# A change to a kernel

A Trainium2 kernel in raw Bass. Each change is traced through the code before it is run; then its result is given, and at the end why.

## The inputs

From the reference program:

~~~python
kernel_name = 'mk_conv_seq_d4_conv_nchw1024_r4_b827c9'
~~~

The reference program's inputs, by name, type and shape:

~~~text
x: float32 [1, 256, 32, 32]
L0_conv_mask: float32 [1, 4, 8, 8]
L0_conv_w1: float32 [64, 64, 1, 1]
L0_conv_w2: float32 [64, 16, 3, 3]
L0_conv_w3: float32 [256, 16, 1, 1]
L1_conv_w1: float32 [64, 256, 1, 1]
L1_conv_gn1_scale: float32 [64]
L1_conv_gn1_bias: float32 [64]
L1_conv_w_off: float32 [27, 64, 3, 3]
L1_conv_b_off: float32 [27]
L1_conv_w2: float32 [64, 64, 3, 3]
L1_conv_gn2_scale: float32 [64]
L1_conv_gn2_bias: float32 [64]
L1_conv_w3: float32 [256, 64, 1, 1]
L1_conv_gn3_scale: float32 [256]
L1_conv_gn3_bias: float32 [256]
L2_conv_w1: float32 [64, 256, 1, 1]
L2_conv_b1: float32 [64]
L2_conv_w_off: float32 [18, 64, 3, 3]
L2_conv_b_off: float32 [18]
L2_conv_w2: float32 [64, 64, 3, 3]
L2_conv_b2: float32 [64]
L2_conv_w3: float32 [256, 64, 1, 1]
L2_conv_b3: float32 [256]
L3_conv_theta_w: float32 [16, 256]
L3_conv_theta_b: float32 [16]
L3_conv_phi_w: float32 [16, 256]
L3_conv_phi_b: float32 [16]
L3_conv_g_w: float32 [16, 256]
L3_conv_g_b: float32 [16]
L3_conv_w_w: float32 [256, 16]
L3_conv_w_b: float32 [256]
L3_conv_bn_gamma: float32 [256]
L3_conv_bn_beta: float32 [256]
~~~

## The kernel

This version passes the check below.

~~~python
from contextlib import ExitStack
import concourse.bass as bass
from concourse import mybir
F32 = mybir.dt.float32
F32R = mybir.dt.float32r
I32 = mybir.dt.int32
ALU = mybir.AluOpType
ACT = mybir.ActivationFunctionType
P = 128
C = 256
CT = C // P
H = W = 32
N = H * W
HALF = N // 2
TILES = N // P
ROWS = P // W
HID = 64
TAPS = 9
TAPSETS = 6
DENSE = 2
GTAPS = TAPS - DENSE
PAIRS = GTAPS // 2
CHUNKS = DENSE * TILES
PARTS = [(0, 4), (4, GTAPS)]
UNITS = len(PARTS) * TILES
LAG = 3
BESIDE = [0, 0, 0, 1, 1, 1, 1, 2, 1, 2, 1, 1, 2, 1, 2, 0]
PREPARE = [(-1, -1, 0), (3, 4, 5)]
HRING = 3
SRING = 4
CORNERS = 4
PATCH = CORNERS * HID
PW = W + 2
GROUPS0 = 4
G0 = HID // GROUPS0
D = 16
EPS = 1e-5
MAGIC = 1.5 * 2.0 ** 23
SLOT = 32
RUN = N // P
RING = 5
TPAD = H
FIRST = [("w1c", CT * G0), ("w1m", CT * GROUPS0), ("mask", 64), ("w2c", TAPSETS * G0),
         ("w2m", GROUPS0), ("w3c", HID), ("w3m", GROUPS0), ("ident", P)]
SECOND = [("g2", P), ("g8", P), ("base", 3 * TILES * TAPS), ("dbase", 3 * CHUNKS), ("sel", 3 * DENSE),
          ("b1w1", CT * HID), ("b1off", TAPS * 27), ("b1boff", 27), ("b1w2", (PAIRS + 1) * HID), ("b1wd", DENSE * HID), ("b1w3", C),
          ("gn1s", 1), ("gn1b", 1), ("gn2s", 1), ("gn2b", 1), ("gn3s", CT), ("gn3b", CT),
          ("b2w1", CT * HID), ("b2off", TAPS * 18), ("b2boff", 18), ("b2w2", (PAIRS + 1) * HID), ("b2wd", DENSE * HID), ("b2w3", C),
          ("b2b1", 1), ("b2b2", 1), ("b2b3", CT),
          ("pgw", CT * 2 * D), ("pgb", 2 * D), ("thw", CT * D), ("thb", 1), ("www", C),
          ("bns", CT), ("bnb", CT)]
B_C1 = 0
B_OM = 2
B_ST = [4, 2]
B_W4 = 3
B_OFF = 4
B_V = 0
B_D = 5
D_BANKS = 3
B_C3 = 4
def width(fields):
    return sum(n for _, n in fields)
def conv_chain(nc, x_in, first_in, second_in, wb_in, grid_in, out):
    with ExitStack() as ctx:
        def sb(name, shape, dt=F32):
            return ctx.enter_context(nc.sbuf_tensor(name, shape, dt))
        def sem(name):
            return ctx.enter_context(nc.semaphore(name))
        x0 = sb("x0", [P, CT, N])
        x1 = sb("x1", [P, CT, N])
        x2 = sb("x2", [P, CT, N])
        x3 = x1
        yo = x0
        first = sb("first", [P, width(FIRST)])
        second = sb("second", [P, width(SECOND)])
        fld = {}
        for tile, fields in ((first, FIRST), (second, SECOND)):
            at = 0
            for name, n in fields:
                fld[name] = tile[:, at:at + n]
                at += n
        ident = fld["ident"]
        mask_x = sb("mask_x", [P, 8, W])
        mask = sb("mask", [P, N])
        w1bd = sb("w1bd", [P, CT, 2, GROUPS0, G0])
        w2bd = sb("w2bd", [P, TAPSETS, GROUPS0, G0])
        w3bd = sb("w3bd", [HID, GROUPS0, HID])
        pad = sb("pad", [P, PW, PW])
        feat = sb("feat", [HID, N + RUN])
        split = sb("split", [P, PW, PW], F32R)
        offw = [sb(f"offw{b}", [P, TAPS, 4, SLOT], F32R) for b in range(2)]
        om_sb = sb("om_sb", [2 * SLOT + 2, N])
        m0 = sb("m0", [P, N])
        hid = 3 * [sb("hid", [HID, N])]
        feat_t = sb("feat_t", [P, RUN + 1, HID])
        bias_pos = [sb(f"bias_pos{b}", [P, 3, TILES, TAPS]) for b in range(2)]
        pos = sb("pos", [P, 3, TILES * TAPS])
        low = sb("low", [P, 2, TILES * TAPS])
        row_y = sb("row_y", [P, TILES * TAPS])
        dist = sb("dist", [P, 2, TILES * TAPS])
        absd = sb("absd", [P, 2, 2, TILES * TAPS])
        hat = sb("hat", [P, 2, 2, TILES * TAPS])
        sig = sb("sig", [P, TILES * TAPS])
        hat_m = sb("hat_m", [P, 2, TILES * TAPS])
        idx = [sb(f"idx{b}", [P, TILES * TAPS], I32) for b in range(2)]
        G = sb("G", [P, RING, GTAPS, PATCH])
        GW = sb("GW", [P, CORNERS, GTAPS, HID])
        GA = sb("GA", [P, 2, 2, GTAPS, HID])
        dbias = [sb(f"dbias{b}", [P, 3, DENSE, TILES]) for b in range(2)]
        sel = sb("sel", [2 * SLOT + 2, DENSE, 3, P])
        V = sb("V", [P, TILES, DENSE, HID])
        near_x = sb("near_x", [P, N])
        hat_x = sb("hat_x", [P, DENSE, N])
        mod_x = m0
        pos_y = sb("pos_y", [P, DENSE, N])
        near_y = sb("near_y", [P, 2, N])
        hat_y_own = sb("hat_y", [P, 2, N])
        hat_y = [hat_y_own[:, 0], hat_y_own[:, 1],
                 pad[:].rearrange("p y x -> p (y x)")[:, 0:N]]
        S_own = sb("S", [P, SRING - 1, N])
        S = [S_own[:, n] for n in range(SRING - 1)] + [mask[:]]
        sT = sb("sT", [P, 2, PAIRS + 1, P])
        st = sb("st", [P, CT, 2, 6])
        mv = sb("mv", [P, CT, 2])
        gm = sb("gm", [P, CT, 2])
        var = sb("var", [P, CT])
        rstd = sb("rstd", [P, CT])
        sc = sb("sc", [P, CT])
        nb = sb("nb", [P, CT])
        zeros = sb("zeros", [TPAD, P])
        half_neg = sb("half_neg", [P, CT])
        pg = sb("pg", [P, TILES, 2 * D])
        th = sb("th", [2 * D, N])
        mt = sb("mt", [D, D])
        at_w = sb("at_w", [D + 1, C])
        ps = ctx.enter_context(nc.psum_tensor("ps", [P, 8, 512], F32))
        table = [nc.dram_tensor(f"table{b}", (TPAD + N, PATCH), F32, kind="Internal").ap()
                 for b in range(2)]
        s_first, s_second, s_wb = sem("s_first"), sem("s_second"), sem("s_wb")
        s_x = [sem(f"s_x{t}") for t in range(CT)]
        s_zero = sem("s_zero")
        s_const = sem("s_const")
        s_mask = sem("s_mask")
        s_wbd = sem("s_wbd")
        s_d = sem("s_d")
        s_c1 = [sem(f"s_c1_{b}") for b in range(3)]
        s_pad = [sem(f"s_pad{b}") for b in range(3)]
        s_hi = [sem(f"s_hi{b}") for b in range(3)]
        s_lo = [sem(f"s_lo{b}") for b in range(3)]
        s_bpos = sem("s_bpos")
        s_offw = sem("s_offw")
        s_omA = sem("s_omA")
        s_omc = sem("s_omc")
        s_c2 = [sem(f"s_c2_{b}") for b in range(3)]
        s_hid = [sem(f"s_hid{b}") for b in range(3)]
        s_c3 = [sem(f"s_c3_{b}") for b in range(3)]
        s_t = [sem(f"s_t{b}") for b in range(3)]
        s_xa = [sem(f"s_xa{b}") for b in range(3)]
        s_xd = [sem(f"s_xd{b}") for b in range(3)]
        s_mv = sem("s_mv")
        s_gm = sem("s_gm")
        s_var = sem("s_var")
        s_pow = sem("s_pow")
        s_sb = sem("s_sb")
        s_tr = sem("s_tr")
        s_om = sem("s_om")
        s_ftA, s_ftD = sem("s_ftA"), sem("s_ftD")
        s_tab = [sem(f"s_tab{b}") for b in range(2)]
        s_pos, s_idx, s_dist, s_abs = sem("s_pos"), sem("s_idx"), sem("s_dist"), sem("s_abs")
        s_hat, s_sig, s_w4 = sem("s_hat"), sem("s_sig"), sem("s_w4")
        s_gather = [[[sem(f"s_gather{b}_{t}_{part}") for part in range(len(PARTS))]
                     for t in range(TILES)] for b in range(2)]
        s_gw = sem("s_gw")
        s_ga = sem("s_ga")
        s_grid = sem("s_grid")
        s_sel = sem("s_sel")
        s_dbias = sem("s_dbias")
        s_V = sem("s_V")
        s_full = [sem(f"s_full{n}") for n in range(D_BANKS)]
        s_free = [sem(f"s_free{n}") for n in range(D_BANKS)]
        s_nx = sem("s_nx")
        s_hx = sem("s_hx")
        s_hxm = sem("s_hxm")
        s_ny = sem("s_ny")
        s_hy = sem("s_hy")
        s_S = sem("s_S")
        s_dense = sem("s_dense")
        s_st = sem("s_st")
        s_sT = sem("s_sT")
        s_pgm, s_pg = sem("s_pgm"), sem("s_pg")
        s_thm, s_th = sem("s_thm"), sem("s_th")
        s_mtm, s_mt, s_atm, s_at = sem("s_mtm"), sem("s_mt"), sem("s_atm"), sem("s_at")
        s_wy, s_fin, s_yo, s_out = sem("s_wy"), sem("s_fin"), sem("s_yo"), sem("s_out")
        block = ctx.enter_context(nc.Block())
        def half(ap, h):
            return ap[:, h * HALF:(h + 1) * HALF]
        def interior(h, upper):
            p0, r0 = (HID, 0) if upper else (0, 1)
            r0 += h * H // 2
            return pad[p0:p0 + HID, r0:r0 + H // 2, 1:1 + W]
        def half_rows(h):
            return slice(1 + h * H // 2, 1 + (h + 1) * H // 2)
        def as_rows(ap):
            return ap.rearrange("p (y x) -> p y x", x=W)
        def quarter(m, h):
            return ps[:, B_C3 + 2 * m + h, :]
        def chunks_at(u):
            return range(sum(BESIDE[:u]), sum(BESIDE[:u + 1]))
        def prepared_at(u, b):
            return [(i, axis) for i in range(DENSE) for axis in range(3 - b)
                    if PREPARE[i][axis] == u]
        QUARTERS = [(h, m) for h in range(2) for m in range(CT)]
        order = [(b, i, axis, h) for b in range(2) for i in range(DENSE)
                 for axis in range(3 - b) for h in range(2)]
        def turn(*which):
            return order.index(which) % D_BANKS, order.index(which) // D_BANKS
        def table_view(tab, row, side):
            return tab[row:row + N, side * P:(side + 1) * P].rearrange("(p j) e -> p j e", j=RUN)
        def table_source():
            ap = feat_t[:, 0:RUN, :]
            return bass.AP(ap.tensor, ap.offset, [list(ap.ap[0]), [HID, RUN], [1, 2 * HID]])
        @block.sync
        def _(sp):
            sp.dma_start(first[:], first_in).then_inc(s_first, 16)
            sp.dma_start(x0[:, 1, :], x_in[1]).then_inc(s_x[1], 16)
            sp.dma_start(second[:], second_in).then_inc(s_second, 16)
            sp.dma_start(at_w[D:D + 1, :], wb_in).then_inc(s_wb, 16)
            sp.dma_start(om_sb[2 * SLOT:, :], grid_in).then_inc(s_grid, 16)
            sp.wait_ge(s_zero, 1)
            for b in range(2):
                sp.dma_start(table[b][0:TPAD, 0:P], zeros[:]).then_inc(s_tab[b], 16)
                sp.dma_start(table[b][N:N + TPAD, P:PATCH], zeros[:]).then_inc(s_tab[b], 16)
            for b in range(2):
                sp.wait_ge(s_ftA, b + 1)
                sp.wait_ge(s_ftD, b + 1)
                sp.dma_start(table_view(table[b], TPAD, 0), table_source()).then_inc(s_tab[b], 16)
            for q, (h, m) in enumerate(QUARTERS):
                if q % 2 == 0:
                    sp.wait_ge(s_yo, q + 1)
                    sp.dma_start(half(out[m], h), half(yo[:, m, :], h)).then_inc(s_out, 16)
            sp.wait_ge(s_out, 16 * len(QUARTERS))
        @block.gpsimd
        def _(pool):
            pool.memset(zeros[:], 0.0).then_inc(s_zero, 1)
            pool.memset(pad[:], 0.0).then_inc(s_const, 1)
            pool.memset(split[:].bitcast(F32), 0.0).then_inc(s_const, 1)
            for b in range(2):
                pool.memset(offw[b][:].bitcast(F32), 0.0).then_inc(s_const, 1)
            pool.memset(feat[:, N:], 0.0).then_inc(s_const, 1)
            pool.memset(half_neg[:], -0.5).then_inc(s_const, 1)
            pool.memset(th[:], 1.0).then_inc(s_const, 1)
            pool.wait_ge(s_first, 16)
            m8 = fld["mask"].rearrange("p (y x) -> p y x", x=8)
            pool.tensor_copy(mask_x[:].rearrange("p y (x r) -> p (y x) r", r=4),
                             fld["mask"][:, :, None].to_broadcast([P, 64, 4])).then_inc(s_mask, 1)
            pool.wait_ge(s_mask, 1)
            pool.tensor_copy(mask[:].rearrange("p (y r x) -> p y r x", r=4, x=W),
                             mask_x[:, :, None, :].to_broadcast([P, 8, 4, W])).then_inc(s_mask, 1)
            def power(norm, p, m):
                pool.wait_ge(s_var, norm)
                pool.tensor_tensor(rstd[0:p, 0:m], var[0:p, 0:m], half_neg[0:p, 0:m],
                                   ALU.pow).then_inc(s_pow, 1)
            def gathers(b):
                pool.wait_ge(s_tab[b], 64)
                for t in range(TILES):
                    done = b * TILES + t
                    if t % (TILES // 2) == 0:
                        pool.wait_ge(s_idx, 2 * b + t // (TILES // 2) + 1)
                    if done >= RING:
                        pool.wait_ge(s_gw, len(PARTS) * (done - RING + 1))
                    for k in range(GTAPS):
                        n = t * TAPS + k
                        pool.indirect_dma_start(
                            out=G[:, done % RING, k, :], out_offset=None, in_=table[b],
                            in_offset=bass.IndirectOffsetOnAxis(ap=idx[b][:, n:n + 1], axis=0),
                        ).then_inc(s_gather[b][t][int(k >= PARTS[1][0])], 16)
            power(1, HID, 1)
            gathers(0)
            power(2, HID, 1)
            power(3, P, CT)
            gathers(1)
            power(4, P, CT)
        @block.vector
        def _(dve):
            steps = [0]
            def then(ins):
                steps[0] += 1
                ins.then_inc(s_d, 1)
                dve.wait_ge(s_d, steps[0])
            def channel_stats(norm, p, m):
                for i in range(m):
                    then(dve.bn_aggr(mv[0:p, i, :], st[0:p, i, :, :].rearrange("p a b -> p (a b)")))
                for i in range(m):
                    ins = dve.scalar_tensor_tensor(out=mv[0:p, i, 1:2], in0=mv[0:p, i, 0:1],
                                                   scalar=mv[0:p, i, 0:1], in1=mv[0:p, i, 1:2],
                                                   op0=ALU.mult, op1=ALU.add)
                    ins.then_inc(s_mv, 1) if i == m - 1 else then(ins)
            def scale_bias(norm, p, m, stats, gamma, beta):
                dve.wait_ge(s_pow, norm)
                then(dve.tensor_tensor(sc[0:p, 0:m], rstd[0:p, 0:m], gamma, ALU.mult))
                then(dve.tensor_tensor(nb[0:p, 0:m], stats, sc[0:p, 0:m], ALU.mult))
                dve.tensor_tensor(nb[0:p, 0:m], beta, nb[0:p, 0:m], ALU.subtract).then_inc(s_sb, 1)
                dve.wait_ge(s_sb, norm)
            def group_norm(norm, p, m, gamma, beta):
                dve.wait_ge(s_gm, norm)
                then(dve.tensor_copy(gm[0:p, 0:m, :],
                                     ps[0:p, B_OM, 0:2 * m].rearrange("p (m s) -> p m s", s=2)))
                then(dve.tensor_tensor(var[0:p, 0:m], gm[0:p, 0:m, 0], gm[0:p, 0:m, 0], ALU.mult))
                then(dve.tensor_tensor(var[0:p, 0:m], gm[0:p, 0:m, 1], var[0:p, 0:m], ALU.subtract))
                dve.tensor_scalar(var[0:p, 0:m], var[0:p, 0:m], EPS, None, ALU.add).then_inc(s_var, 1)
                scale_bias(norm, p, m, gm[0:p, 0:m, 0], gamma, beta)
            dve.wait_ge(s_first, 16)
            w1c = fld["w1c"].rearrange("p (t o) -> p t o", t=CT)
            w1m = fld["w1m"].rearrange("p (t g) -> p t g", t=CT)
            for twice in range(2):
                dve.tensor_tensor(w1bd[:, :, twice],
                                  w1c[:, :, None, :].to_broadcast([P, CT, GROUPS0, G0]),
                                  w1m[:, :, :, None].to_broadcast([P, CT, GROUPS0, G0]),
                                  ALU.mult).then_inc(s_wbd, 1)
            w2c = fld["w2c"].rearrange("p (t o) -> p t o", t=TAPSETS)
            dve.tensor_tensor(w2bd[:], w2c[:, :, None, :].to_broadcast([P, TAPSETS, GROUPS0, G0]),
                              fld["w2m"][:, None, :, None].to_broadcast([P, TAPSETS, GROUPS0, G0]),
                              ALU.mult).then_inc(s_wbd, 1)
            dve.tensor_tensor(w3bd[:], fld["w3c"][0:HID, None, :].to_broadcast([HID, GROUPS0, HID]),
                              fld["w3m"][0:HID, :, None].to_broadcast([HID, GROUPS0, HID]),
                              ALU.mult).then_inc(s_wbd, 1)
            dve.wait_ge(s_mask, 2)
            dve.wait_ge(s_const, 7)
            for h in range(2):
                dve.wait_ge(s_c1[0], h + 1)
                then(dve.tensor_tensor(half(m0, h), ps[:, B_C1 + h, :], half(mask, h), ALU.mult))
                for upper in range(2):
                    p0 = HID * upper
                    dve.scalar_tensor_tensor(out=interior(h, upper),
                                             in0=as_rows(half(m0[p0:p0 + HID], h)), scalar=0.0,
                                             in1=as_rows(half(mask[p0:p0 + HID], h)),
                                             op0=ALU.max, op1=ALU.mult).then_inc(s_pad[0], 1)
            dve.wait_ge(s_second, 16)
            base = fld["base"].rearrange("p (a t k) -> p a t k", a=3, k=TAPS)
            dve.tensor_copy(sel[:].rearrange("p d a q -> p (d a) q"),
                            fld["sel"][0:2 * SLOT + 2, :, None]
                            .to_broadcast([2 * SLOT + 2, 3 * DENSE, P])).then_inc(s_sel, 1)
            dbase = fld["dbase"].rearrange("p (a d t) -> p a d t", a=3, d=DENSE)
            for b in range(2):
                bo = fld[f"b{b + 1}boff"].rearrange("p (a k) -> p a k", k=TAPS)
                dve.tensor_tensor(dbias[b][:, 0:3 - b], dbase[:, 0:3 - b],
                                  bo[:, 0:3 - b, GTAPS:, None].to_broadcast([P, 3 - b, DENSE, TILES]),
                                  ALU.add).then_inc(s_dbias, 1)
                n = (3 - b) * TAPS
                for a in range(3 - b):
                    dve.tensor_tensor(bias_pos[b][:, a], base[:, a],
                                      bo[:, a, None, :].to_broadcast([P, TILES, TAPS]),
                                      ALU.add).then_inc(s_bpos, 1)
                w = fld[f"b{b + 1}off"].rearrange("p (t o) -> p t o", o=n)
                then(dve.tensor_copy(offw[b][:, :, 0, 0:n], w))
                dve.tensor_tensor(offw[b][:, :, 1, 0:n], w, offw[b][:, :, 0, 0:n].bitcast(F32),
                                  ALU.subtract).then_inc(s_offw, 1)
            for h in range(2):
                dve.wait_ge(s_c2[0], h + 1)
                dve.scalar_tensor_tensor(out=half(hid[0], h), in0=ps[0:HID, B_OM + h, :], scalar=0.0,
                                         in1=half(mask[0:HID], h), op0=ALU.max,
                                         op1=ALU.mult).then_inc(s_hid[0], 1)
            for q, (h, m) in enumerate(QUARTERS):
                if m:
                    dve.wait_ge(s_c3[0], q + 1)
                    dve.tensor_scalar(half(x1[:, m, :], h), quarter(m, h), 0.0, None,
                                      ALU.max).then_inc(s_xd[0], 1)
            def split_image(b):
                for h in range(2):
                    rows = slice(1 + h * H // 2, 1 + (h + 1) * H // 2)
                    src = as_rows(half(feat, h))
                    dve.wait_ge(s_pad[b], h + 1)
                    hi = split[0:HID, rows, 1:1 + W]
                    dve.tensor_copy(hi, src).then_inc(s_hi[b], 1)
                    dve.wait_ge(s_hi[b], h + 1)
                    dve.tensor_tensor(split[HID:P, rows, 1:1 + W], src, hi.bitcast(F32),
                                      ALU.subtract).then_inc(s_lo[b], 1)
            def sampling(b):
                axes = 3 - b
                dve.wait_ge(s_tr, b + 1)
                dve.tensor_copy(feat_t[:, RUN, :], ps[:, B_C1 + 1, 0:HID]).then_inc(s_ftD, 1)
                if b:
                    dve.wait_ge(s_w4, 1)
                if not b:
                    dve.wait_ge(s_bpos, 5)
                for h in range(2):
                    om = (ps[:, B_OM + h, 0:TILES * SLOT]
                          .rearrange("p (t s o) -> p t s o", s=2, o=SLOT))
                    tiles = slice(h * TILES // 2, (h + 1) * TILES // 2)
                    n = slice(h * TILES // 2 * TAPS, (h + 1) * TILES // 2 * TAPS)
                    dve.wait_ge(s_om, 2 * b + h + 1)
                    out_pos = pos[:, 0:axes, n].rearrange("p a (t k) -> p t a k", k=TAPS)
                    for part, other in enumerate((bias_pos[b][:, 0:axes, tiles]
                                                  .rearrange("p a t k -> p t a k"), out_pos)):
                        dve.tensor_tensor(
                            out_pos,
                            om[:, :, part, 0:axes * TAPS].rearrange("p t (a k) -> p t a k", k=TAPS),
                            other, ALU.add).then_inc(s_pos, 1)
                        dve.wait_ge(s_pos, 4 * b + 2 * h + part + 1)
                    then(dve.tensor_scalar(low[:, :, n], pos[:, 0:2, n], -0.5, 0.0, ALU.add, ALU.max))
                    then(dve.tensor_scalar(low[:, :, n], low[:, :, n], MAGIC, MAGIC + W - 2,
                                           ALU.add, ALU.min))
                    then(dve.tensor_scalar(row_y[:, n], low[:, 1, n], MAGIC - TPAD // W, float(W),
                                           ALU.subtract, ALU.mult))
                    dve.scalar_tensor_tensor(out=idx[b][:, n], in0=low[:, 0, n], scalar=MAGIC,
                                             in1=row_y[:, n], op0=ALU.subtract,
                                             op1=ALU.add).then_inc(s_idx, 1)
                dve.scalar_tensor_tensor(out=dist[:], in0=low[:], scalar=MAGIC, in1=pos[:, 0:2],
                                         op0=ALU.subtract, op1=ALU.subtract).then_inc(s_dist, 1)
                dve.wait_ge(s_hat, b + 1)
                hy = hat[:, :, 1, :]
                if b == 0:
                    dve.wait_ge(s_sig, 1)
                    then(dve.tensor_tensor(hat_m[:], hat[:, :, 1, :],
                                           sig[:, None, :].to_broadcast([P, 2, TILES * TAPS]), ALU.mult))
                    hy = hat_m[:]
                w4 = ps[:, B_W4, 0:TILES * TAPS * CORNERS].rearrange("p (n y x) -> p n y x", x=2, y=2)
                hx = hat[:, :, 0, :]
                dve.tensor_tensor(
                    w4, hx.rearrange("p r n -> p n r")[:, :, None, :].to_broadcast([P, TILES * TAPS, 2, 2]),
                    hy.rearrange("p r n -> p n r")[:, :, :, None].to_broadcast([P, TILES * TAPS, 2, 2]),
                    ALU.mult).then_inc(s_w4, 1)
                dve.wait_ge(s_w4, b + 1)
            def modulate(i):
                dve.wait_ge(s_hx, i + 1)
                for h in range(2):
                    n, count = turn(0, i, 2, h)
                    dve.wait_ge(s_free[n], count + 1)
                dve.tensor_tensor(hat_x[:, i], hat_x[:, i], mod_x[:], ALU.mult).then_inc(s_hxm, 1)
                dve.wait_ge(s_hxm, i + 1)
            def positions_y(b, u):
                for i, axis in prepared_at(u, b):
                    if axis == 1:
                        for h in range(2):
                            n, count = turn(b, i, 1, h)
                            dve.wait_ge(s_full[n], count + 1)
                            dve.tensor_copy(half(pos_y[:, i], h), ps[:, B_D + n, :]).then_inc(s_free[n], 1)
            def weigh(b):
                positions_y(b, -1)
                for h in range(2):
                    dve.wait_ge(s_V, 2 * b + h + 1)
                    dve.tensor_copy(half(V[:].rearrange("p t d e -> p (t d e)"), h),
                                    ps[:, B_V + h, :])
                for u in range(UNITS):
                    for c in chunks_at(u + 1):
                        cd = b * CHUNKS + c
                        if c % TILES == 0:
                            if b == 0:
                                modulate(c // TILES)
                            else:
                                dve.wait_ge(s_hx, DENSE + c // TILES + 1)
                        dve.wait_ge(s_hy, cd + 1)
                        if cd >= SRING:
                            dve.wait_ge(s_dense, cd - SRING + 1)
                        dve.tensor_tensor(S[cd % SRING], hat_y[cd % HRING], hat_x[:, c // TILES],
                                          ALU.mult).then_inc(s_S, 1)
                    t, part = divmod(u, len(PARTS))
                    k0, k1 = PARTS[part]
                    done = b * UNITS + u
                    w = ps[:, B_W4, (t * TAPS + k0) * CORNERS:(t * TAPS + k1) * CORNERS]
                    dve.wait_ge(s_gather[b][t][part], 16 * (k1 - k0))
                    if done >= 2:
                        dve.wait_ge(s_ga, done - 1)
                    dve.tensor_tensor(
                        GW[:, :, k0:k1].rearrange("p c k e -> p k c e"),
                        G[:, (b * TILES + t) % RING, k0:k1].rearrange("p k (c e) -> p k c e", e=HID),
                        w.rearrange("p (k c) -> p k c", c=CORNERS)[:, :, :, None]
                        .to_broadcast([P, k1 - k0, CORNERS, HID]), ALU.mult).then_inc(s_gw, 1)
                    dve.wait_ge(s_gw, done + 1)
                    if done >= 4:
                        dve.wait_ge(s_st, done - 3)
                    dve.tensor_tensor(GA[:, t % 2, :, k0:k1], GW[:, 0:2, k0:k1], GW[:, 2:4, k0:k1],
                                      ALU.add).then_inc(s_ga, 1)
                    positions_y(b, u)
            for h in range(2):
                dve.wait_ge(s_c1[1], h + 1)
                then(dve.bn_stats(st[0:HID, 0, h, :], ps[0:HID, B_C1 + h, :]))
            channel_stats(1, HID, 1)
            group_norm(1, HID, 1, fld["gn1s"][0:HID], fld["gn1b"][0:HID])
            split_image(1)
            sampling(0)
            weigh(0)
            for h in range(2):
                dve.wait_ge(s_c2[1], h + 1)
                then(dve.bn_stats(st[0:HID, 0, h, :], ps[0:HID, B_C1 + h, :]))
            channel_stats(2, HID, 1)
            group_norm(2, HID, 1, fld["gn2s"][0:HID], fld["gn2b"][0:HID])
            for q, (h, m) in enumerate(QUARTERS):
                dve.wait_ge(s_c3[1], q + 1)
                then(dve.bn_stats(st[:, m, h, :], quarter(m, h)))
            channel_stats(3, P, CT)
            group_norm(3, P, CT, fld["gn3s"], fld["gn3b"])
            for h, m in QUARTERS:
                dve.scalar_tensor_tensor(out=half(x2[:, m, :], h), in0=quarter(m, h),
                                         scalar=sc[:, m:m + 1], in1=half(x1[:, m, :], h),
                                         op0=ALU.mult, op1=ALU.add).then_inc(s_t[1], 1)
            split_image(2)
            sampling(1)
            weigh(1)
            for q, (h, m) in enumerate(QUARTERS):
                if m:
                    dve.wait_ge(s_c3[2], q + 1)
                    dve.tensor_scalar(half(x3[:, m, :], h), quarter(m, h), fld["b2b3"][:, m:m + 1], 0.0,
                                      ALU.add, ALU.max).then_inc(s_xd[2], 1)
            dve.wait_ge(s_pgm, 1)
            dve.tensor_tensor(pg[:], ps[:, B_OM, 0:TILES * 2 * D].rearrange("p (t e) -> p t e", e=2 * D),
                              fld["pgb"][:, None, :].to_broadcast([P, TILES, 2 * D]),
                              ALU.add).then_inc(s_pg, 1)
            dve.wait_ge(s_mtm, 1)
            dve.tensor_scalar(mt[:], ps[0:D, B_W4, 0:D], 1.0 / N, None, ALU.mult).then_inc(s_mt, 1)
            dve.wait_ge(s_atm, 1)
            dve.tensor_copy(at_w[0:D, :], ps[0:D, B_W4, 0:C]).then_inc(s_at, 1)
            for q, (h, m) in enumerate(QUARTERS):
                dve.wait_ge(s_wy, q + 1)
                then(dve.bn_stats(st[:, m, h, :], quarter(m, h)))
            for m in range(CT):
                then(dve.bn_aggr(mv[:, m, :], st[:, m, :, :].rearrange("p a b -> p (a b)")))
            dve.tensor_scalar(var[:], mv[:, :, 1], EPS, None, ALU.add).then_inc(s_var, 1)
            scale_bias(4, P, CT, mv[:, :, 0], fld["bns"], fld["bnb"])
            for q, (h, m) in enumerate(QUARTERS):
                dve.wait_ge(s_fin, q + 1)
                dve.tensor_tensor(half(yo[:, m, :], h), half(yo[:, m, :], h), half(x3[:, m, :], h),
                                  ALU.add).then_inc(s_yo, 1)
        @block.scalar
        def _(act):
            act.dma_start(x0[:, 0, :], x_in[0]).then_inc(s_x[0], 16)
            for q, (h, m) in enumerate(QUARTERS):
                if not m:
                    act.wait_ge(s_c3[0], q + 1)
                    act.activation(half(x1[:, m, :], h), quarter(m, h), ACT.Relu).then_inc(s_xa[0], 1)
            def features(b, scale, bias):
                for h in range(2):
                    act.activation(half(feat, h), ps[0:HID, B_C1 + h, :], ACT.Relu,
                                   scale=scale, bias=bias).then_inc(s_pad[b], 1)
            def sampling(b):
                act.wait_ge(s_tr, b + 1)
                act.activation(feat_t[:, 0:RUN, :], ps[:, B_C1, :].rearrange("p (j e) -> p j e", e=HID),
                               ACT.Copy).then_inc(s_ftA, 1)
                act.wait_ge(s_ftA, b + 1)
                act.wait_ge(s_ftD, b + 1)
                act.dma_start(table_view(table[b], 0, 1), table_source()).then_inc(s_tab[b], 16)
                for h in range(2):
                    act.wait_ge(s_omc, 2 * b + h + 1)
                    act.activation(half(om_sb[0:2 * SLOT], h), ps[0:2 * SLOT, B_OFF + h, :],
                                   ACT.Copy).then_inc(s_omA, 1)
                if b == 0:
                    act.wait_ge(s_pos, 4)
                    act.activation(sig[:], pos[:, 2], ACT.Sigmoid).then_inc(s_sig, 1)
                act.wait_ge(s_dist, b + 1)
                for r in range(2):
                    act.activation(absd[:, r], dist[:], ACT.Abs, bias=float(r)).then_inc(s_abs, 1)
                act.wait_ge(s_abs, 2 * b + 2)
                act.activation(hat[:], absd[:], ACT.Relu, scale=-1.0, bias=1.0).then_inc(s_hat, 1)
            def prepare_x(b, i):
                done = b * DENSE + i
                if b:
                    act.wait_ge(s_S, (i + 1) * TILES)
                if done:
                    act.wait_ge(s_hx, done)
                for h in range(2):
                    n, count = turn(b, i, 0, h)
                    act.wait_ge(s_full[n], count + 1)
                    act.activation(half(near_x, h), ps[:, B_D + n, :], ACT.Abs,
                                   bias=dbias[b][:, 0, i, 0:1]).then_inc(s_free[n], 1)
                for h in range(2):
                    n, count = turn(b, i, 0, h)
                    act.wait_ge(s_free[n], count + 1)
                act.activation(hat_x[:, i], near_x[:], ACT.Relu, scale=-1.0, bias=1.0).then_inc(s_hx, 1)
            def prepare_modulation(b, i):
                if i:
                    act.wait_ge(s_hxm, i)
                for h in range(2):
                    n, count = turn(b, i, 2, h)
                    act.wait_ge(s_full[n], count + 1)
                    act.activation(half(mod_x, h), ps[:, B_D + n, :], ACT.Sigmoid,
                                   bias=dbias[b][:, 2, i, 0:1]).then_inc(s_free[n], 1)
            def prepare(b, u):
                for i, axis in prepared_at(u, b):
                    if axis == 0:
                        prepare_x(b, i)
                    if axis == 2:
                        prepare_modulation(b, i)
            def chunk(b, c):
                cd = b * CHUNKS + c
                if c % TILES == 0:
                    for h in range(2):
                        n, count = turn(b, c // TILES, 1, h)
                        act.wait_ge(s_free[n], count + 1)
                if cd >= 2:
                    act.wait_ge(s_hy, cd - 1)
                if cd >= HRING:
                    act.wait_ge(s_S, cd - HRING + 1)
                act.activation(near_y[:, c % 2], pos_y[:, c // TILES], ACT.Abs,
                               bias=dbias[b][:, 1, c // TILES, c % TILES:c % TILES + 1]).then_inc(s_ny, 1)
                act.wait_ge(s_ny, cd + 1)
                act.activation(hat_y[cd % HRING], near_y[:, c % 2], ACT.Relu,
                               scale=-1.0, bias=1.0).then_inc(s_hy, 1)
            def samples(b):
                act.wait_ge(s_dbias, 2)
                prepare(b, -1)
                for u in range(UNITS):
                    for c in chunks_at(u + 3):
                        chunk(b, c)
                    t, part = divmod(u, len(PARTS))
                    act.wait_ge(s_st, b * UNITS + u + 1)
                    act.activation(sT[:, t % 2, 2 * part:2 * part + 2], ps[:, B_ST[part], 0:2 * P]
                                   .rearrange("p (q n) -> p q n", n=P), ACT.Copy).then_inc(s_sT, 1)
                    prepare(b, u)
            act.wait_ge(s_sb, 1)
            features(1, sc[0:HID, 0:1], nb[0:HID, 0:1])
            sampling(0)
            samples(0)
            act.wait_ge(s_sb, 2)
            for h in range(2):
                act.activation(half(hid[1], h), ps[0:HID, B_C1 + h, :], ACT.Relu,
                               scale=sc[0:HID, 0:1], bias=nb[0:HID, 0:1]).then_inc(s_hid[1], 1)
            for q, (h, m) in enumerate(QUARTERS):
                act.wait_ge(s_t[1], q + 1)
                act.activation(half(x2[:, m, :], h), half(x2[:, m, :], h), ACT.Relu,
                               bias=nb[:, m:m + 1]).then_inc(s_xd[1] if m else s_xa[1], 1)
            act.wait_ge(s_c1[2], 2)
            features(2, 1.0, fld["b2b1"][0:HID])
            sampling(1)
            samples(1)
            for h in range(2):
                act.wait_ge(s_c2[2], h + 1)
                act.activation(half(hid[2], h), ps[0:HID, B_C1 + h, :], ACT.Relu,
                               bias=fld["b2b2"][0:HID]).then_inc(s_hid[2], 1)
            for q, (h, m) in enumerate(QUARTERS):
                if not m:
                    act.wait_ge(s_c3[2], q + 1)
                    act.activation(half(x3[:, m, :], h), quarter(m, h), ACT.Relu,
                                   bias=fld["b2b3"][:, m:m + 1]).then_inc(s_xa[2], 1)
            for h in range(2):
                act.wait_ge(s_thm, h + 1)
                act.activation(half(th[0:D], h), ps[0:D, B_C1 + h, :], ACT.Identity,
                               bias=fld["thb"][0:D]).then_inc(s_th, 1)
            act.wait_ge(s_sb, 4)
            for q, (h, m) in enumerate(QUARTERS):
                act.activation(half(yo[:, m, :], h), quarter(m, h), ACT.Identity,
                               scale=sc[:, m:m + 1], bias=nb[:, m:m + 1]).then_inc(s_fin, 1)
                if q % 2:
                    act.wait_ge(s_yo, q + 1)
                    act.dma_start(half(out[m], h), half(yo[:, m, :], h)).then_inc(s_out, 16)
        @block.tensor
        def _(pe):
            def conv1(b, weights, src, ready=()):
                m = weights.shape[2]
                for h in range(2):
                    for halves in ready:
                        pe.wait_ge(halves, h + 1)
                    for t in range(CT):
                        mm = pe.matmul(ps[0:m, B_C1 + h, :], weights[:, t, :], half(src[:, t, :], h),
                                       start=(t == 0), stop=(t == CT - 1))
                    mm.then_inc(s_c1[b], 1)
            def tapsets():
                return [(P, 0, kx) for kx in range(3)] + [(HID, 2, kx) for kx in range(3)]
            def residual(src, quarters):
                for h, m in quarters:
                    pe.matmul(quarter(m, h), ident, half(src[:, m, :], h), start=True, stop=False)
            def conv3(b, weights, start):
                for h in range(2):
                    pe.wait_ge(s_hid[b], h + 1)
                    for m in range(CT):
                        pe.matmul(quarter(m, h), weights[:, m * P:(m + 1) * P], half(hid[b], h),
                                  start=start, stop=True).then_inc(s_c3[b], 1)
            def group_stats(norm, p, m, matrix):
                pe.wait_ge(s_mv, norm)
                pe.matmul(ps[0:p, B_OM, 0:2 * m], matrix[0:p, 0:p],
                          mv[0:p, 0:m, :].rearrange("p m s -> p (m s)"),
                          start=True, stop=True).then_inc(s_gm, 1)
            def features(b):
                pe.wait_ge(s_pad[b + 1], 2)
                for j in range(RUN + 1):
                    tr = pe.transpose(ps[:, B_C1 + j // RUN, (j % RUN) * HID:(j % RUN + 1) * HID],
                                      feat[:, j:j + (P - 1) * RUN + 1:RUN], ident[0:HID, 0:HID])
                tr.then_inc(s_tr, 1)
                pe.wait_ge(s_offw, b + 1)
                pe.wait_ge(s_lo[b + 1], 2)
                def to_pixels(h):
                    pe.wait_ge(s_omA, 2 * b + h + 1)
                    for t in range(TILES // 2):
                        om = pe.transpose(ps[:, B_OM + h, t * 2 * SLOT:(t + 1) * 2 * SLOT],
                                          half(om_sb[0:2 * SLOT], h)[:, t * P:(t + 1) * P],
                                          ident[0:2 * SLOT, 0:2 * SLOT])
                    om.then_inc(s_om, 1)
                for h in range(2):
                    for k in range(TAPS):
                        r = h * H // 2 + k // 3
                        om = pe.matmul(ps[:, B_OFF + h, :],
                                       offw[b][:, k].rearrange("p s o -> p (s o)"),
                                       split[:, r:r + H // 2, k % 3:k % 3 + W],
                                       start=(k == 0), stop=(k == TAPS - 1))
                        if h and k == 3:
                            to_pixels(0)
                    om.then_inc(s_omc, 1)
                to_pixels(1)
            def deform(b, weights, dense_weights):
                w = weights.rearrange("p (q o) -> p q o", o=HID)
                for h in range(2):
                    for t in range(4):
                        mm = pe.matmul(ps[:, B_V + h, t * P:(t + 1) * P],
                                       feat[:, (4 * h + t) * P:(4 * h + t + 1) * P],
                                       dense_weights[0:HID, :], start=True, stop=True)
                    mm.then_inc(s_V, 1)
                def positions(u):
                    for i, axis in prepared_at(u, b):
                        for h in range(2):
                            n, count = turn(b, i, axis, h)
                            if count:
                                pe.wait_ge(s_free[n], count)
                            pe.matmul(ps[:, B_D + n, :], sel[:, i, axis, :], half(om_sb, h),
                                      start=True, stop=True).then_inc(s_full[n], 1)
                def dense(c):
                    pe.wait_ge(s_S, b * CHUNKS + c + 1)
                    for h in range(2):
                        mm = pe.matmul(ps[0:HID, B_C1 + h, :], V[:, c % TILES, c // TILES, :],
                                       half(S[(b * CHUNKS + c) % SRING], h), start=(c == 0),
                                       stop=(c == CHUNKS - 1 and h == 0))
                    mm.then_inc(s_dense, 1)
                def pairs(u):
                    return range(u % 2 * 2, u % 2 * 2 + 2)
                def contract(u):
                    t = u // len(PARTS)
                    pe.wait_ge(s_sT, b * UNITS + u + 1)
                    for q in pairs(u):
                        mm = pe.matmul(ps[0:HID, B_C1 + t // 4, t % 4 * P:(t % 4 + 1) * P], w[:, q, :],
                                       sT[:, t % 2, q], start=False, stop=(u == UNITS - 1 and q == PAIRS))
                    if u == UNITS - 1:
                        mm.then_inc(s_c2[b + 1], 2)
                if b == 0:
                    pe.wait_ge(s_grid, 16)
                    pe.wait_ge(s_sel, 1)
                positions(-1)
                for u in range(UNITS):
                    for c in chunks_at(u):
                        dense(c)
                    if u == UNITS - 1 and b:
                        residual(x2, QUARTERS[1:])
                    t, part = divmod(u, len(PARTS))
                    done = b * UNITS + u
                    if u >= LAG:
                        contract(u - LAG)
                    if u == UNITS - 1:
                        for late in range(u - LAG + 1, u):
                            contract(late)
                        if b:
                            residual(x2, QUARTERS[:1])
                    pe.wait_ge(s_ga, done + 1)
                    if done >= 2:
                        pe.wait_ge(s_sT, done - 1)
                    for q in pairs(u):
                        k = min(2 * q, GTAPS - 2)
                        for c in range(2):
                            mm = pe.matmul(ps[:, B_ST[part], q % 2 * P:(q % 2 + 1) * P],
                                           GA[:, t % 2, c, k:k + 2, :].rearrange("p k e -> p (k e)"),
                                           ident, is_transpose=True, start=(c == 0), stop=(c == 1))
                    mm.then_inc(s_st, 1)
                    positions(u)
                contract(UNITS - 1)
            pe.wait_ge(s_wbd, 4)
            for t in range(CT):
                pe.wait_ge(s_x[t], 16)
            conv1(0, w1bd[:].rearrange("p t d g o -> p t (d g o)"), x0)
            residual(x0, QUARTERS)
            pe.wait_ge(s_pad[0], 4)
            for h in range(2):
                for e, (p, r, kx) in enumerate(tapsets()):
                    r0 = r + h * H // 2
                    mm = pe.matmul(ps[0:HID, B_OM + h, :], w2bd[0:p, e].rearrange("p g o -> p (g o)"),
                                   pad[0:p, r0:r0 + H // 2, kx:kx + W],
                                   start=(e == 0), stop=(e == TAPSETS - 1))
                mm.then_inc(s_c2[0], 1)
            conv3(0, w3bd[:].rearrange("p g o -> p (g o)"), False)
            pe.wait_ge(s_second, 16)
            conv1(1, fld["b1w1"].rearrange("p (t o) -> p t o", o=HID), x1, (s_xa[0], s_xd[0]))
            group_stats(1, HID, 1, fld["g2"])
            features(0)
            deform(0, fld["b1w2"], fld["b1wd"])
            group_stats(2, HID, 1, fld["g2"])
            conv3(1, fld["b1w3"][0:HID], True)
            group_stats(3, P, CT, fld["g8"])
            conv1(2, fld["b2w1"].rearrange("p (t o) -> p t o", o=HID), x2, (s_xa[1], s_xd[1]))
            features(1)
            deform(1, fld["b2w2"], fld["b2wd"])
            conv3(2, fld["b2w3"][0:HID], False)
            pgw = fld["pgw"].rearrange("p (t e) -> p t e", e=2 * D)
            thw = fld["thw"].rearrange("p (t e) -> p t e", e=D)
            for h in range(2):
                pe.wait_ge(s_xa[2], h + 1)
                pe.wait_ge(s_xd[2], h + 1)
                for t in range(h * TILES // 2, (h + 1) * TILES // 2):
                    for i in range(CT):
                        mm = pe.matmul(ps[:, B_OM, t * 2 * D:(t + 1) * 2 * D],
                                       x3[:, i, t * P:(t + 1) * P], pgw[:, i, :],
                                       start=(i == 0), stop=(i == CT - 1))
                if h:
                    mm.then_inc(s_pgm, 1)
                for i in range(CT):
                    mm = pe.matmul(ps[0:D, B_C1 + h, :], thw[:, i, :], half(x3[:, i, :], h),
                                   start=(i == 0), stop=(i == CT - 1))
                mm.then_inc(s_thm, 1)
            pe.wait_ge(s_pg, 1)
            for t in range(TILES):
                mm = pe.matmul(ps[0:D, B_W4, 0:D], pg[:, t, D:2 * D], pg[:, t, 0:D],
                               start=(t == 0), stop=(t == TILES - 1))
            mm.then_inc(s_mtm, 1)
            pe.wait_ge(s_mt, 1)
            pe.matmul(ps[0:D, B_W4, 0:C], mt[:], fld["www"][0:D], start=True, stop=True).then_inc(s_atm, 1)
            pe.wait_ge(s_at, 1)
            pe.wait_ge(s_wb, 16)
            pe.wait_ge(s_th, 2)
            for h, m in QUARTERS:
                pe.matmul(quarter(m, h), at_w[:, m * P:(m + 1) * P], half(th[0:D + 1], h),
                          start=True, stop=True).then_inc(s_wy, 1)
def constants():
    import numpy as np
    p = np.arange(P)
    w1m = np.zeros((P, CT, GROUPS0), np.float32)
    for t in range(CT):
        w1m[p, t, 2 * t + p // HID] = 1
    wm = np.zeros((P, GROUPS0), np.float32)
    wm[p, p % HID // G0] = 1
    k = np.arange(TAPS)
    base = np.zeros((P, 3, TILES, TAPS), np.float32)
    t = np.arange(TILES)[None, :, None]
    base[:, 0] = (p % W)[:, None, None] + k % 3 - 1 + 0 * t
    base[:, 1] = (p // W)[:, None, None] + ROWS * t + k // 3 - 1
    dbase = np.zeros((P, 3, DENSE, TILES), np.float32)
    dbase[:, 0] = (GTAPS + np.arange(DENSE))[None, :, None] % 3 - 1 - (p % W)[:, None, None]
    dbase[:, 1] = ((GTAPS + np.arange(DENSE))[None, :, None] // 3 - 1 - (p // W)[:, None, None]
                   - ROWS * np.arange(TILES)[None, None, :])
    sel = np.zeros((P, DENSE, 3), np.float32)
    for i in range(DENSE):
        for axis in range(3):
            sel[[axis * TAPS + GTAPS + i, SLOT + axis * TAPS + GTAPS + i], i, axis] = 1
            if axis < 2:
                sel[2 * SLOT + axis, i, axis] = 1
    return {"w1m": w1m, "w2m": wm, "w3m": wm, "ident": np.eye(P, dtype=np.float32),
            "g2": np.kron(np.eye(P // 2), np.full((2, 2), 1 / 2)).astype(np.float32),
            "g8": np.kron(np.eye(P // 8), np.full((8, 8), 1 / 8)).astype(np.float32),
            "base": base, "dbase": dbase, "sel": sel}
def pack(fields, parts):
    import numpy as np
    packed = np.zeros((P, width(fields)), np.float32)
    at = 0
    for name, n in fields:
        a = parts[name]
        a = a.reshape(a.shape[0], -1)
        packed[:a.shape[0], at:at + a.shape[1]] = a
        at += n
    return packed
def lay_out(i):
    import numpy as np
    def col(v):
        return v.reshape(-1, P).T
    def twice(v):
        return np.concatenate([v, v]).reshape(P, 1)
    def tapsets(w):
        top = w[:, :, 0, :].transpose(1, 2, 0)
        mid = w[:, :, 1, :].transpose(1, 2, 0)
        low = w[:, :, 2, :].transpose(1, 2, 0)
        return np.concatenate([np.concatenate([top, low], 1), np.concatenate([mid, np.zeros_like(low)], 1)], 0)
    def taps(w):
        return np.tile(w.reshape(w.shape[0], HID, TAPS).transpose(1, 2, 0), (2, 1, 1))
    def channels(w):
        return w.reshape(w.shape[0], CT, P).transpose(2, 1, 0)
    def dense(w):
        return w.reshape(HID, HID, TAPS)[:, :, GTAPS:].transpose(1, 2, 0)
    def pairs(w):
        w = w.reshape(HID, HID, TAPS).transpose(2, 1, 0)[:GTAPS]
        w = np.concatenate([w[:-1], np.zeros_like(w[:1]), w[-1:]], 0)
        return w.reshape(PAIRS + 1, P, HID).transpose(1, 0, 2)
    def rows(v):
        return np.broadcast_to(v.reshape(1, -1), (P, v.size))
    xy = [2 * k + 1 for k in range(TAPS)] + [2 * k for k in range(TAPS)]
    w1 = i["L0_conv_w1"].reshape(CT, 2, G0, HID).transpose(1, 3, 0, 2).reshape(P, CT * G0)
    m = i["L0_conv_mask"].reshape(GROUPS0, 64)
    w3 = i["L0_conv_w3"].reshape(GROUPS0, HID, G0).transpose(0, 2, 1).reshape(HID, HID)
    w2 = tapsets(i["L0_conv_w2"].reshape(GROUPS0, G0, G0, 3, 3).transpose(1, 0, 2, 3, 4)
                 .reshape(G0, HID, 3, 3))
    parts = dict(constants())
    parts.update({
        "w1c": w1, "mask": np.tile(np.repeat(m, G0, 0), (2, 1)), "w2c": w2, "w3c": w3,
        "b1w1": channels(i["L1_conv_w1"].reshape(HID, C)), "b1off": taps(i["L1_conv_w_off"]),
        "b1boff": rows(i["L1_conv_b_off"]), "b1w2": pairs(i["L1_conv_w2"]),
        "b1wd": dense(i["L1_conv_w2"]), "b2wd": dense(i["L2_conv_w2"]),
        "b1w3": i["L1_conv_w3"].reshape(C, HID).T,
        "gn1s": twice(i["L1_conv_gn1_scale"]), "gn1b": twice(i["L1_conv_gn1_bias"]),
        "gn2s": twice(i["L1_conv_gn2_scale"]), "gn2b": twice(i["L1_conv_gn2_bias"]),
        "gn3s": col(i["L1_conv_gn3_scale"]), "gn3b": col(i["L1_conv_gn3_bias"]),
        "b2w1": channels(i["L2_conv_w1"].reshape(HID, C)), "b2off": taps(i["L2_conv_w_off"][xy]),
        "b2boff": rows(i["L2_conv_b_off"][xy]), "b2w2": pairs(i["L2_conv_w2"]),
        "b2w3": i["L2_conv_w3"].reshape(C, HID).T,
        "b2b1": twice(i["L2_conv_b1"]), "b2b2": twice(i["L2_conv_b2"]), "b2b3": col(i["L2_conv_b3"]),
        "pgw": channels(np.concatenate([i["L3_conv_phi_w"], i["L3_conv_g_w"]])),
        "pgb": rows(np.concatenate([i["L3_conv_phi_b"], i["L3_conv_g_b"]])),
        "thw": channels(i["L3_conv_theta_w"]), "thb": i["L3_conv_theta_b"].reshape(D, 1),
        "www": i["L3_conv_w_w"].T, "bns": col(i["L3_conv_bn_gamma"]), "bnb": col(i["L3_conv_bn_beta"]),
    })
    return {"x": i["x"].reshape(CT, P, N), "first": pack(FIRST, parts), "second": pack(SECOND, parts),
            "w_b": i["L3_conv_w_b"].reshape(1, C),
            "grid": np.stack([np.arange(N) % W, np.arange(N) // W]).astype(np.float32)}
def kernel(**inputs):
    import numpy as np
    import concourse.bacc as bacc
    from concourse.bass_utils import run_bass_kernel_spmd as run
    arrays = {f"in_{k}": np.ascontiguousarray(v)
              for k, v in lay_out({k: np.asarray(v) for k, v in inputs.items()}).items()}
    nc = bacc.Bacc("TRN2", target_bir_lowering=False, num_devices=1)
    args = [nc.dram_tensor(k, a.shape, mybir.dt.from_np(a.dtype), kind="ExternalInput").ap()
            for k, a in arrays.items()]
    out = nc.dram_tensor("out", (CT, P, N), F32, kind="ExternalOutput").ap()
    conv_chain(nc, *args, out)
    r = run(nc, [arrays], core_ids=[0])
    return r.results[0]["out"].reshape(1, C, H, W)
~~~

## The check

Each version is built for the chip and then run in the instruction-level simulator with its race detector on. The run must end, and the outputs must be finite and agree with the reference within bounds. A version can fail by a data race, a semaphore race, a deadlock, NaN or inf, wrong values, a read of memory that it has not written, or a refusal by the build. The simulator fills memory that was never written with NaN and refuses most reads of bytes that still belong to an earlier tile. The race detector takes semaphore waits and drains, with what follows from them, as order. Queue order serves between TensorE's matmuls and transposes, except in the row-tile case below; on another engine it does not order a compute instruction's write after an earlier compute instruction's read, whatever the distance. It also counts as data races, when nothing orders them, two engines on one PSUM bank and 32-partition quadrant, reads included; two matmuls from different row tiles of one tiling mode into one bank and quadrant; and two Pool instructions in which different Q7 cores both read or both write the same 16 partitions, the cores being counted from each operand's start partition. A wait on an engine's compute instruction covers its earlier compute instructions. Most reads of SBUF or PSUM bytes last written under another tensor's name are refused, padding included.

## Change 1, to the kernel above

~~~diff
--- before.py
+++ after.py
@@ -24,7 +24,7 @@
 PARTS = [(0, 4), (4, GTAPS)]
 UNITS = len(PARTS) * TILES
 LAG = 3
-BESIDE = [0, 0, 0, 1, 1, 1, 1, 2, 1, 2, 1, 1, 2, 1, 2, 0]
+BESIDE = [0, 0, 1, 1, 1, 1, 1, 1, 1, 2, 1, 1, 2, 1, 2, 0]
 PREPARE = [(-1, -1, 0), (3, 4, 5)]
 HRING = 3
 SRING = 4
~~~

### Trace

1. The diff has one hunk, the `BESIDE` list. Entry 2 goes from 0 to 1 and entry 7 from 2 to 1. It feeds `chunks_at`, which three engines use: TensorE through `chunks_at(u)`, VectorE through `chunks_at(u + 1)` and ScalarE through `chunks_at(u + 3)`. In play are `pos_y`, `near_y`, `hat_y`, `S`, the C1 banks, and `s_ny`, `s_hy`, `s_S`, `s_dense`, `s_free`.

2. Sum check. Old: 0+0+0+1+1+1+1+2+1+2+1+1+2+1+2+0 = 16. New: 0+0+1+1+1+1+1+1+1+2+1+1+2+1+2+0 = 16. `CHUNKS` is 2·8 = 16, so the total fits. New placement: chunk 0 at slot 2, 1 at 3, 2 at 4, 3 at 5, 4 at 6, 5 at 7, 6 at 8, 7 and 8 at 9. Chunks 0 to 4 come one slot earlier; from chunk 5 on nothing moves.

3. Does each engine visit slot 2? TensorE takes u = 0..15, so slots 0..15, and slot 2 falls at u = 2. VectorE takes slots 1..16, and slot 2 falls at u = 1. ScalarE takes slots 3..18: `for c in chunks_at(u + 3)` at u = 0 starts with slot 3. Slot 2 would need u = -1, which the loop does not have. Formerly slots 0..2 were empty, so nothing was lost; now chunk 0 is never emitted on ScalarE, in either block.

4. The first ScalarE chunk of block 0 is therefore `chunk(0, 1)`, with cd = 1. The guard `if c % TILES == 0:` is false for c = 1, so `act.wait_ge(s_free[n], count + 1)` for turn (0, 0, 1, h) is not emitted. That was the wait for VectorE's copy into `pos_y[:, 0]`. `cd >= 2` and `cd >= HRING` are false as well.

5. Does some other wait order the `pos_y` read? Before it, ScalarE runs `act.wait_ge(s_dbias, 2)` and `prepare_x(0, 0)`. That waits on `s_full[0] >= 1` and `s_full[1] >= 1`, TensorE's axis-0 products, then on `s_free[0] >= 1` and `s_free[1] >= 1`. By `order`, the entries are (0,0,0,0) bank 0, (0,0,0,1) bank 1, (0,0,1,0) bank 2, (0,0,1,1) bank 0 count 1. The two free counts are met by ScalarE's own Abs instructions. VectorE's copies increment `s_free[2]` to 1 and `s_free[0]` to 2, and ScalarE waits on neither. `s_st` is waited on only after the chunk.

6. Do both accesses take place? VectorE, after `sampling(0)`, enters `weigh(0)` and runs `positions_y(0, -1)`. It needs `s_full[2] >= 1` and `s_full[0] >= 2`. TensorE's second product in bank 0 needs `s_free[0] >= 1`, which `prepare_x` gives. So `dve.tensor_copy(half(pos_y[:, i], h), ...)` runs for both halves, and ScalarE's `near_y[:, c % 2], pos_y[:, c // TILES]` read runs too. The engines synchronise only through semaphores, as the Trainium skill's architecture overview states. The write and read of `pos_y[:, 0]` are hence unordered on every schedule; if the read leads, it finds unwritten NaN in part.

7. What follows on ScalarE? That Abs raises `s_ny` to 1. Next is `act.wait_ge(s_ny, cd + 1)`, which asks for 2. Only ScalarE's chunks increment `s_ny`, so the wait is never met. ScalarE stops; VectorE then stops at `s_hy >= 1` for its chunk 0, and TensorE at `s_S >= 1`. A hang is certain too, after the read of step 6.

8. Remaining places. The VectorE multiply for chunk 0 now lands at u = 1 after `modulate(0)`, which needs `s_free` of axis 2, i = 0. That preparation is at u = 0 by `PREPARE[0][2] = 0`, ahead of slot 2 on TensorE, so this dependency does not itself form a cycle. `dense(0)` at u = 2 still precedes the first `contract` at u = LAG = 3, so `start=(c == 0)` keeps its place. The ring rules count cd and are untouched for later chunks.

9. Weighing: two certain faults come from the omitted chunk 0. The unordered `pos_y` pair executes before the machine can be found stuck, so a detector following the run would meet it first; the `s_ny` hang is the close second, and would be named instead if the stall is reported ahead of races. The forecast is a data race on `pos_y`, with no route to a pass.

Verdict before the run: it fails with a data race (chance of passing: 2 in 100).

### Result

The version failed with a data race.

~~~text
RaceCondition: Single-core race (core 0)
WRITE(pos_y) without proper synchronization with prior op READ(pos_y) which is Activation instruction #17, but this WRITE is only synchronized with Activation instructions through #13.
Prior Instruction I-1047 : ACT Activation out=[dt.float32@near_y_set+1024:[[2048, 128], [1, 1024]]] in=[dt.float32@pos_y_set:[[2048, 128], [1, 1024]], dt.float32@dbias0_set+17:[[48, 128], [1, 1]], 1, 0] func=ActivationFunctionType.Abs  update:S[s_ny]++1
Current Instruction I-557 : DVE TensorCopy wait:S[s_full2]>=1 out=[dt.float32@pos_y_set:[[2048, 128], [1, 512]]] in=[dt.float32@ps_set+3584:[[4096, 128], [1, 512]]]  update:S[s_free2]++1
~~~

## Trying a fix

Steps 3 to 5 found it: ScalarE skips slot 2, so its first chunk has c = 1 and no `s_free` wait. Instruction #17 is that `near_y` Abs (`dbias0` at +17); VectorE's `pos_y` copy I-557 sees only #13. ScalarE has to issue slots 0 to 2 first.

~~~diff
--- before.py
+++ after.py
@@ -599,4 +599,7 @@
                 act.wait_ge(s_dbias, 2)
                 prepare(b, -1)
+                for slot in range(3):
+                    for c in chunks_at(slot):
+                        chunk(b, c)
                 for u in range(UNITS):
                     for c in chunks_at(u + 3):
~~~

Chunk 0 returns in both blocks with its `s_free` waits, so the `pos_y` read follows both copies and `s_ny` counts match. Those copies need only `prepare_x`, already issued. Chunk 3 at u = 2 needs `s_S` at 1, which VectorE gives at its u = 1 after the modulation prepared at u = 0. `dense(0)` still precedes the first `contract`. The remaining risk is a ring wait in the shifted chunks 1 to 4; recounted, none closes a cycle. Chance of passing: 93 in 100.

The patched version passed the check.

The run confirms that issuing slots 0 to 2 ahead of ScalarE's loop closes the race and leaves no hang in the simulator; the patched version was not run on a chip. This is a cure: all of the new `BESIDE` stays, and the only waits added are those of the missing chunk. Slots 0 and 1 are empty, so their part is untested. VectorE's `chunks_at(u + 1)` would still skip a chunk in slot 0.

## Why change 1 failed

The rule is that engines synchronise only through semaphores, as the Trainium skill's architecture overview states, so a wait inside a skipped chunk orders nothing. Before the change `BESIDE[2]` = 0 kept chunk 0 in slot 3, the first that ScalarE's loop reaches, and its `s_free` waits stood ahead of the read.

A chip would be harmed: the read is unordered there, and by the code ScalarE then waits for `s_ny` at 2 with 1 available (not run).

The trace in hindsight. The forecast was right. Steps 3 to 5 decided it and hold: slot 2 missed, guard skipped, no other wait.

Step 7 is false on where the engines stop. "VectorE then stops at `s_hy >= 1`": VectorE stops earlier, in `modulate(0)`, since ScalarE is stuck before `prepare(b, 0)`; turn (0, 0, 2, 0) is bank 1, count 1, so it needs `s_free[1]` at 2 and finds 1. "TensorE at `s_S >= 1`": TensorE stops at u = 1 on `s_ga` at 2, which VectorE never raises past 1.

The hang itself follows from the code and was not run. The patched version lacks it, because ScalarE issues chunk 0 before its loop.

To carry over. When a schedule list is read by several engines at different offsets, check the first index each loop reaches against the first nonzero entry: a skipped first item also drops the waits guarded inside it.
